# Per-head marker write ahead of the Pool engine's causal masking in the layers phase

A Trainium2 kernel in raw Bass, reviewed for correctness before it was run.

## The reference

~~~python
import numpy as np
import jax
import jax.numpy as jnp
def _softmax(x, axis=-1):
    return jax.nn.softmax(x, axis=axis)
def _gelu(x):
    return jax.nn.gelu(x, approximate=True)
def _silu(x):
    return jax.nn.silu(x)
def _sigmoid(x):
    return jax.nn.sigmoid(x)
def _layernorm(x, axis=-1, eps=1e-05):
    m = jnp.mean(x, axis=axis, keepdims=True)
    v = jnp.var(x, axis=axis, keepdims=True)
    return (x - m) / jnp.sqrt(v + eps)
def _scatter_add(tgt, idx, src, axis=0):
    return tgt.at[idx].add(src)
def _segment_sum(src, seg, n):
    return jax.ops.segment_sum(src, seg, n)
kernel_name = 'mk_prb_d1_jaxref_r4_f2e13b'
def setup_inputs(seed: int=0):
    np.random.seed(seed)
    _w = jnp.asarray
    def _L0_attn_setup():
        import jax, jax.numpy as jnp
        import numpy as np
        N_HEADS = 16
        ROPE_BASE = 10000.0
        def _rope(x):
            B, L, H, Dh = x.shape
            half = Dh // 2
            inv_freq = 1.0 / ROPE_BASE ** (jnp.arange(0, half, dtype=jnp.float32) / half)
            ang = jnp.arange(L, dtype=jnp.float32)[:, None] * inv_freq[None, :]
            cos = jnp.concatenate([jnp.cos(ang), jnp.cos(ang)], axis=-1).astype(x.dtype)
            sin = jnp.concatenate([jnp.sin(ang), jnp.sin(ang)], axis=-1).astype(x.dtype)
            cos = cos[None, :, None, :]
            sin = sin[None, :, None, :]
            x1, x2 = (x[..., :half], x[..., half:])
            rot = jnp.concatenate([-x2, x1], axis=-1)
            return x * cos + rot * sin
        key = jax.random.key(seed)
        k1, k2, k3 = jax.random.split(key, 3)
        B, L, D = (2, 512, 256)
        x = jax.random.normal(k1, (B, L, D), dtype=jnp.float32)
        w_qkv = jax.random.normal(k2, (3 * D, D), dtype=jnp.float32) * D ** (-0.5)
        w_out = jax.random.normal(k3, (D, D), dtype=jnp.float32) * D ** (-0.5)
        return {'x': x, 'w_qkv': w_qkv, 'w_out': w_out}
    _L0_attn_in = _L0_attn_setup()
    def _L0_ffn_setup():
        import jax, jax.numpy as jnp
        import numpy as np
        DIM = 256
        DEPTH = 2
        HEADS = 8
        DIM_HEAD = 64
        WINDOW = 128
        INNER = HEADS * DIM_HEAD
        HID = int(DIM * 4 * 2 / 3)
        B, N = (2, 2048)
        QK_SCALE = 8.0
        def shift_token(t):
            t1, t2 = jnp.split(t, 2, axis=-1)
            t2 = jnp.pad(t2, ((0, 0), (1, 0), (0, 0)))[:, :-1]
            return jnp.concatenate([t1, t2], axis=-1)
        def l2norm(t):
            return t / jnp.clip(jnp.linalg.norm(t, axis=-1, keepdims=True), 1e-12)
        def rotate_half(x):
            x1, x2 = jnp.split(x, 2, axis=-1)
            return jnp.concatenate([-x2, x1], axis=-1)
        def rotary_xpos(q, k):
            n = q.shape[-2]
            half_idx = jnp.arange(0, DIM_HEAD, 2, dtype=jnp.float32)
            inv_freq = 1.0 / 10000.0 ** (half_idx / DIM_HEAD)
            t = jnp.arange(n, dtype=jnp.float32)
            freqs = t[:, None] * inv_freq[None, :]
            freqs = jnp.concatenate([freqs, freqs], axis=-1)
            base = (half_idx + 0.4 * DIM_HEAD) / (1.4 * DIM_HEAD)
            power = (t - n // 2) / float(WINDOW // 2)
            scale = base[None, :] ** power[:, None]
            scale = jnp.concatenate([scale, scale], axis=-1)
            cos, sin = (jnp.cos(freqs), jnp.sin(freqs))
            q = q * cos * scale + rotate_half(q) * sin * scale
            k = k * cos / scale + rotate_half(k) * sin / scale
            return (q, k)
        def local_attention(q, k, v):
            b, h, n, d = q.shape
            w = n // WINDOW
            bq = q.reshape(b, h, w, WINDOW, d) * QK_SCALE
            bk = k.reshape(b, h, w, WINDOW, d)
            bv = v.reshape(b, h, w, WINDOW, d)
            def look_around(t):
                p = jnp.pad(t, ((0, 0), (0, 0), (1, 0), (0, 0), (0, 0)))
                return jnp.concatenate([p[:, :, :w], p[:, :, 1:]], axis=3)
            bk, bv = (look_around(bk), look_around(bv))
            bt = jnp.arange(n).reshape(w, WINDOW)
            btp = jnp.pad(bt, ((1, 0), (0, 0)), constant_values=-1)
            btk = jnp.concatenate([btp[:w], btp[1:]], axis=1)
            sim = jnp.einsum('bhwid,bhwjd->bhwij', bq, bk)
            i = bt[:, :, None]
            j = btk[:, None, :]
            mask = (i < j) | (i > j + WINDOW) | (j == -1)
            sim = jnp.where(mask, -jnp.finfo(sim.dtype).max, sim)
            attn = jax.nn.softmax(sim, axis=-1)
            out = jnp.einsum('bhwij,bhwjd->bhwid', attn, bv)
            return out.reshape(b, h, n, d)
        def _layer(x, wqkv, qs, ksc, wo, lg, lb, w1, b1, w2, b2):
            b, n, _ = x.shape
            h = shift_token(x)
            qkv = h @ wqkv
            q, k, v = jnp.split(qkv, 3, axis=-1)
            to_heads = lambda t: t.reshape(b, n, HEADS, DIM_HEAD).transpose(0, 2, 1, 3)
            q, k, v = (to_heads(q), to_heads(k), to_heads(v))
            q = l2norm(q) * qs
            k = l2norm(k) * ksc
            q, k = rotary_xpos(q, k)
            o = local_attention(q, k, v)
            o = o.transpose(0, 2, 1, 3).reshape(b, n, INNER)
            x = x + o @ wo
            h = shift_token(x)
            mu = h.mean(-1, keepdims=True)
            var = h.var(-1, keepdims=True)
            h = (h - mu) / jnp.sqrt(var + 1e-05) * lg + lb
            h = h @ w1 + b1
            a, g = jnp.split(h, 2, axis=-1)
            h = a * jax.nn.gelu(g, approximate=False)
            x = x + h @ w2 + b2
            return x
        key = jax.random.key(seed)
        ks = jax.random.split(key, 6)
        return {'x': jax.random.normal(ks[0], (B, N, DIM), jnp.float32), 'wqkv': jax.random.normal(ks[1], (DEPTH, DIM, 3 * INNER), jnp.float32) * 0.02, 'q_scale': jnp.ones((DEPTH, DIM_HEAD), jnp.float32), 'k_scale': jnp.ones((DEPTH, DIM_HEAD), jnp.float32), 'wo': jax.random.normal(ks[2], (DEPTH, INNER, DIM), jnp.float32) * 0.02, 'ln_g': jnp.ones((DEPTH, DIM), jnp.float32), 'ln_b': jnp.zeros((DEPTH, DIM), jnp.float32), 'w1': jax.random.normal(ks[3], (DEPTH, DIM, 2 * HID), jnp.float32) * 0.02, 'b1': jnp.zeros((DEPTH, 2 * HID), jnp.float32), 'w2': jax.random.normal(ks[4], (DEPTH, HID, DIM), jnp.float32) * 0.02, 'b2': jnp.zeros((DEPTH, DIM), jnp.float32)}
    _L0_ffn_in = _L0_ffn_setup()
    _d = {'L0_attn_x': _L0_attn_in['x'], 'L0_attn_w_qkv': _L0_attn_in['w_qkv'], 'L0_attn_w_out': _L0_attn_in['w_out'], 'L0_ffn_wqkv': _L0_ffn_in['wqkv'], 'L0_ffn_q_scale': _L0_ffn_in['q_scale'], 'L0_ffn_k_scale': _L0_ffn_in['k_scale'], 'L0_ffn_wo': _L0_ffn_in['wo'], 'L0_ffn_ln_g': _L0_ffn_in['ln_g'], 'L0_ffn_ln_b': _L0_ffn_in['ln_b'], 'L0_ffn_w1': _L0_ffn_in['w1'], 'L0_ffn_b1': _L0_ffn_in['b1'], 'L0_ffn_w2': _L0_ffn_in['w2'], 'L0_ffn_b2': _L0_ffn_in['b2']}
    _x0 = _d['L0_attn_x']
    _d['L0_attn_x'] = jax.random.normal(jax.random.fold_in(jax.random.key(seed), 1), (16, 512, 256), dtype=_x0.dtype)
    del _x0
    return _d
def reference(L0_attn_x, L0_attn_w_qkv, L0_attn_w_out, L0_ffn_wqkv, L0_ffn_q_scale, L0_ffn_k_scale, L0_ffn_wo, L0_ffn_ln_g, L0_ffn_ln_b, L0_ffn_w1, L0_ffn_b1, L0_ffn_w2, L0_ffn_b2):
    def _L0_attn_ref(x, w_qkv, w_out):
        import jax, jax.numpy as jnp
        import numpy as np
        N_HEADS = 16
        ROPE_BASE = 10000.0
        def _rope(x):
            B, L, H, Dh = x.shape
            half = Dh // 2
            inv_freq = 1.0 / ROPE_BASE ** (jnp.arange(0, half, dtype=jnp.float32) / half)
            ang = jnp.arange(L, dtype=jnp.float32)[:, None] * inv_freq[None, :]
            cos = jnp.concatenate([jnp.cos(ang), jnp.cos(ang)], axis=-1).astype(x.dtype)
            sin = jnp.concatenate([jnp.sin(ang), jnp.sin(ang)], axis=-1).astype(x.dtype)
            cos = cos[None, :, None, :]
            sin = sin[None, :, None, :]
            x1, x2 = (x[..., :half], x[..., half:])
            rot = jnp.concatenate([-x2, x1], axis=-1)
            return x * cos + rot * sin
        B, L, D = x.shape
        H = N_HEADS
        Dh = D // H
        qkv = jnp.einsum('bld,ed->ble', x, w_qkv)
        q, k, v = jnp.split(qkv, 3, axis=-1)
        q = q.reshape(B, L, H, Dh)
        k = k.reshape(B, L, H, Dh)
        v = v.reshape(B, L, H, Dh)
        q = _rope(q)
        k = _rope(k)
        scale = 1.0 / jnp.sqrt(jnp.asarray(Dh, dtype=x.dtype))
        scores = jnp.einsum('blhd,bmhd->bhlm', q, k) * scale
        attn = jax.nn.softmax(scores, axis=-1)
        out = jnp.einsum('bhlm,bmhd->blhd', attn, v).reshape(B, L, D)
        return jnp.einsum('bld,ed->ble', out, w_out)
    def _L0_ffn_ref(x, wqkv, q_scale, k_scale, wo, ln_g, ln_b, w1, b1, w2, b2):
        import jax, jax.numpy as jnp
        import numpy as np
        DIM = 256
        DEPTH = 2
        HEADS = 8
        DIM_HEAD = 64
        WINDOW = 128
        INNER = HEADS * DIM_HEAD
        HID = int(DIM * 4 * 2 / 3)
        B, N = (2, 2048)
        QK_SCALE = 8.0
        def shift_token(t):
            t1, t2 = jnp.split(t, 2, axis=-1)
            t2 = jnp.pad(t2, ((0, 0), (1, 0), (0, 0)))[:, :-1]
            return jnp.concatenate([t1, t2], axis=-1)
        def l2norm(t):
            return t / jnp.clip(jnp.linalg.norm(t, axis=-1, keepdims=True), 1e-12)
        def rotate_half(x):
            x1, x2 = jnp.split(x, 2, axis=-1)
            return jnp.concatenate([-x2, x1], axis=-1)
        def rotary_xpos(q, k):
            n = q.shape[-2]
            half_idx = jnp.arange(0, DIM_HEAD, 2, dtype=jnp.float32)
            inv_freq = 1.0 / 10000.0 ** (half_idx / DIM_HEAD)
            t = jnp.arange(n, dtype=jnp.float32)
            freqs = t[:, None] * inv_freq[None, :]
            freqs = jnp.concatenate([freqs, freqs], axis=-1)
            base = (half_idx + 0.4 * DIM_HEAD) / (1.4 * DIM_HEAD)
            power = (t - n // 2) / float(WINDOW // 2)
            scale = base[None, :] ** power[:, None]
            scale = jnp.concatenate([scale, scale], axis=-1)
            cos, sin = (jnp.cos(freqs), jnp.sin(freqs))
            q = q * cos * scale + rotate_half(q) * sin * scale
            k = k * cos / scale + rotate_half(k) * sin / scale
            return (q, k)
        def local_attention(q, k, v):
            b, h, n, d = q.shape
            w = n // WINDOW
            bq = q.reshape(b, h, w, WINDOW, d) * QK_SCALE
            bk = k.reshape(b, h, w, WINDOW, d)
            bv = v.reshape(b, h, w, WINDOW, d)
            def look_around(t):
                p = jnp.pad(t, ((0, 0), (0, 0), (1, 0), (0, 0), (0, 0)))
                return jnp.concatenate([p[:, :, :w], p[:, :, 1:]], axis=3)
            bk, bv = (look_around(bk), look_around(bv))
            bt = jnp.arange(n).reshape(w, WINDOW)
            btp = jnp.pad(bt, ((1, 0), (0, 0)), constant_values=-1)
            btk = jnp.concatenate([btp[:w], btp[1:]], axis=1)
            sim = jnp.einsum('bhwid,bhwjd->bhwij', bq, bk)
            i = bt[:, :, None]
            j = btk[:, None, :]
            mask = (i < j) | (i > j + WINDOW) | (j == -1)
            sim = jnp.where(mask, -jnp.finfo(sim.dtype).max, sim)
            attn = jax.nn.softmax(sim, axis=-1)
            out = jnp.einsum('bhwij,bhwjd->bhwid', attn, bv)
            return out.reshape(b, h, n, d)
        def _layer(x, wqkv, qs, ksc, wo, lg, lb, w1, b1, w2, b2):
            b, n, _ = x.shape
            h = shift_token(x)
            qkv = h @ wqkv
            q, k, v = jnp.split(qkv, 3, axis=-1)
            to_heads = lambda t: t.reshape(b, n, HEADS, DIM_HEAD).transpose(0, 2, 1, 3)
            q, k, v = (to_heads(q), to_heads(k), to_heads(v))
            q = l2norm(q) * qs
            k = l2norm(k) * ksc
            q, k = rotary_xpos(q, k)
            o = local_attention(q, k, v)
            o = o.transpose(0, 2, 1, 3).reshape(b, n, INNER)
            x = x + o @ wo
            h = shift_token(x)
            mu = h.mean(-1, keepdims=True)
            var = h.var(-1, keepdims=True)
            h = (h - mu) / jnp.sqrt(var + 1e-05) * lg + lb
            h = h @ w1 + b1
            a, g = jnp.split(h, 2, axis=-1)
            h = a * jax.nn.gelu(g, approximate=False)
            x = x + h @ w2 + b2
            return x
        for l in range(DEPTH):
            x = _layer(x, wqkv[l], q_scale[l], k_scale[l], wo[l], ln_g[l], ln_b[l], w1[l], b1[l], w2[l], b2[l])
        return x
    x = L0_attn_x
    xn = _layernorm(x, axis=-1)
    x = x + _L0_attn_ref(xn, L0_attn_w_qkv, L0_attn_w_out) + _L0_ffn_ref(xn, L0_ffn_wqkv, L0_ffn_q_scale, L0_ffn_k_scale, L0_ffn_wo, L0_ffn_ln_g, L0_ffn_ln_b, L0_ffn_w1, L0_ffn_b1, L0_ffn_w2, L0_ffn_b2)
    return x
_drawn_inputs = setup_inputs
def setup_inputs(seed=0):
    import zlib
    import numpy as np
    out = dict(_drawn_inputs(seed))
    spreads = {'L0_ffn_q_scale': (1.0, 0.6),
     'L0_ffn_k_scale': (1.0, 0.6),
     'L0_ffn_ln_g': (1.0, 0.6),
     'L0_ffn_ln_b': (0.0, 0.8),
     'L0_ffn_b1': (0.0, 0.8),
     'L0_ffn_b2': (0.0, 0.1)}
    factors = {'L0_ffn_wqkv': 3.031, 'L0_ffn_wo': 2.993}
    for name, (base, spread) in spreads.items():
        noise = np.random.default_rng([zlib.crc32(name.encode()), seed]).standard_normal(out[name].shape)
        drawn = base * np.exp(spread * noise) if base else spread * noise
        out[name] = jnp.asarray(drawn.astype(out[name].dtype))
    for name, factor in factors.items():
        out[name] = (out[name] * factor).astype(out[name].dtype)
    return out
~~~

## The kernel before

This version failed with a data race:

~~~text
RaceCondition: Single-core race (core 0)
WRITE(f_mark_l) without proper synchronization with prior op WRITE(f_mark_l) which is Pool instruction #101, but this WRITE is only synchronized with Pool instructions through #100.
Prior Instruction I-12508 :  PL Memset wait:S[f_free_p2]>=R[Pool_tmp_12505] out=[dt.float32@f_mark_l_set:[[1, 1], [1, 1]]] mode=Const constant=0  update:S[f_l2_seen]++1
Current Instruction I-12514 :  PL Memset wait:S[f_free_p1]>=R[Pool_tmp_12511] out=[dt.float32@f_mark_l_set:[[1, 1], [1, 1]]] mode=Const constant=0  update:S[f_l2_seen]++1
~~~

Parts that the change does not touch are left out, as marked.

~~~python
from contextlib import ExitStack
import numpy as np
import concourse.bass as bass
from concourse import mybir
ALU = mybir.AluOpType
ACT = mybir.ActivationFunctionType
AX = mybir.AxisListType
F32, F16, BF16, I32 = mybir.dt.float32, mybir.dt.float16, mybir.dt.bfloat16, mybir.dt.int32
P = 128
WSCALE = 1024.0
KBOOST = 32.0
EPS = 1e-5
NORM_MIN = 1e-12
MASKED = -1e30
MAGIC = float(0x5F3759DF)
class Signal:
    def __init__(self, sem, name, per):
        self.sem, self.name, self.per, self.seen = sem, name, per, {}
    def up(self, I, n=1):
        self.seen[I.id] = self.seen.get(I.id, 0) + n
        return self.sem, n
    def at(self, I, n):
# ... lines 23 to 27 left out
class Inst:
    def __init__(self, id, par, add, first=False):
        self.id, self.par, self.add, self.first, self.b = id, par, add, first, None
class Section:
    def __init__(self, name, steps, loop=None):
# ... lines 33 to 73 left out
class Phase:
    def __init__(self, nc, ctx, name, counts, pools, sections, tiles_of, outer=1, slow={}):
# ... lines 76 to 80 left out
        self.full = {s: ctx.enter_context(nc.semaphore(f"{name}_full_{s}")) for s in slots}
        self.free = {s: ctx.enter_context(nc.semaphore(f"{name}_free_{s}")) for s in slots}
    def new_signal(self, name):
        s = Signal(self.ctx.enter_context(self.nc.semaphore(f"{self.name}_{name}")), name,
# ... lines 85 to 104 left out
class Walk:
# ... lines 106 to 114 left out
    def body(self, sec, steps, i, layer):
        self.sec, self.i, self.layer = sec, i, layer
        for step in sec.steps:
            kind, I, *args = step
            if kind not in steps:
                continue
            I.b = I.add(i)
            I.local = I.b
            if layer is not None:
# ... lines 124 to 154 left out
def rsqrt(dve, link, v, y, t):
    link(dve.tensor_scalar(t.bitcast(I32), v.bitcast(I32), 1, None, ALU.logical_shift_right))
    link(dve.tensor_scalar(y.bitcast(I32), t.bitcast(I32), -1.0, MAGIC, ALU.mult, ALU.add))
    for _ in range(3):
        link(dve.tensor_tensor(t, y, y, ALU.mult))
        link(dve.scalar_tensor_tensor(t, t, -0.5, v, ALU.mult, ALU.mult))
        link(dve.scalar_tensor_tensor(y, t, 1.5, y, ALU.add, ALU.mult))
def rope_tables(T, H):
    Dh = H
# ... lines 164 to 194 left out
def full_attention_phase(nc, counts, x, w_qkv, w_out, out, attn_res):
    B, T, D = x.shape
    NT, NC = T // P, D // P
    H = 16
    DH = D // H
    HG = 4
    NG = H // HG
    VW = P // HG
    SW = 4 * DH + 2
# ... lines 204 to 207 left out
    order = """T.M2,3,0 T.M2,3,1 T.MV,3,0 B.M1,0 B.M1,1 T.MV,3,1 T.M2,3,2 B.M1,2 T.MV,3,2 T.M2,3,3 B.M1,3 T.MV,3,3
# ... lines 209 to 213 left out
               B.M2,2,3 B.MV,2,2 A.MS,2 A.SS,3 B.MV,2,3 B.MO,2 A.MS,3"""
    def a(name, par, add, first=False):
        return Inst(name, par, add, first)
    sections = [
        Section("start", woven(order, A=a("A_0", 0, lambda i: 0, True))),
        Section("first", woven(order, B=a("B_0", 0, lambda i: 0), A=a("A_1", 1, lambda i: 1))
                + woven(order, B=a("B_1", 1, lambda i: 1), T=a("T_0", 0, lambda i: 0), A=a("A_2", 0, lambda i: 2))),
        Section("pairs", woven(order, B=a("B_even", 0, lambda i: i * 2), T=a("T_odd", 1, lambda i: i * 2 - 1),
                               A=a("A_odd", 1, lambda i: i * 2 + 1))
                + woven(order, B=a("B_odd", 1, lambda i: i * 2 + 1), T=a("T_even", 0, lambda i: i * 2),
                        A=a("A_even", 0, lambda i: i * 2 + 2)), loop=(1, B // 2 - 1)),
        Section("end", woven(order, B=a("B_14", 0, lambda i: last - 1), T=a("T_13", 1, lambda i: last - 2),
                             A=a("A_15", 1, lambda i: last))
# ... lines 227 to 244 left out
    with ExitStack() as ctx:
        def sb(name, shape, dt):
            return ctx.enter_context(nc.sbuf_tensor("m_" + name, shape, dt))
        ph = Phase(nc, ctx, "m", counts, pools, sections, tiles_of)
        psum = {s: ctx.enter_context(nc.psum_tensor("m_" + s, [P, 1024], F32)) for s in pools["pair"]}
        psum |= {s: ctx.enter_context(nc.psum_tensor("m_" + s, [P, 512], F32)) for s in pools["acc"]}
# ... lines 251 to 261 left out
        QT, KT = [[sb(f"{n}{p}", [P, H, T], F16) for p in range(2)] for n in ("QT", "KT")]
# ... lines 263 to 265 left out
        OT = [sb(f"OT{r}", [P, T], F32) for r in range(2)]
# ... lines 267 to 281 left out
        w_loaded, zeroed = [ctx.enter_context(nc.semaphore("m_" + n)) for n in ("w_loaded", "zeroed")]
        w_hi, const_done = [ctx.enter_context(nc.semaphore("m_" + n)) for n in ("w_hi", "const_done")]
        sp_held = ctx.enter_context(nc.semaphore("m_sp_held"))
        w_lo, ident_done = [ctx.enter_context(nc.semaphore("m_" + n)) for n in ("w_lo", "ident_done")]
# ... lines 286 to 432 left out
        def _(dve):
# ... lines 434 to 464 left out
            def ln_rsqrt(I, link):
                link(dve.tensor_scalar(var[:], mv[:, :, 1], EPS, None, ALU.add))
                rsqrt(dve, link, var[:], rstd[:], tmp[:])
            def ln_apply(I, link):
# ... lines 469 to 534 left out
            def mp(I):
                dve.wait_ge(*w.is_full("MP"))
                dve.wait_ge(*res_stored.at(I, 0))
                dve.scalar_tensor_tensor(res[:].rearrange("p t d -> p (t d)"), psum[w.slot("MP")][:, :], 1 / WSCALE,
                                         xin[I.par][:].rearrange("p t d -> p (t d)"), ALU.mult, ALU.add)\
                    .then_inc(*w.frees("MP"))
                dve.memset(mark_r[:], 0.0).then_inc(*res_ready.up(I))
            w.run({"LN": ln, "XT": xt, "MQ": mq, "SS": ss, "MS": ms, "M1": m1, "MO": mo, "MT": mt, "MP": mp})
        @block.gpsimd
        def _(pool):
            w = Walk(ph, pool)
            identities(pool, ident_done, (ident, identf))
            def mq(I, t):
                pool.wait_ge(*w.is_drained("MQ", t))
                pool.tensor_tensor(rc[t % 2][:], rc[t % 2][:], rs[t % 2][:], ALU.add).then_inc(*summed.up(I))
            w.run({"MQ": mq})
        @block.sync
# ... lines 552 to 580 left out
def layers_phase(nc, counts, wqkv, q_scale, k_scale, wo, ln_g, ln_b, w1, b1, w2, b2, out, attn_res):
    B, T, D = out.shape
    L = wqkv.shape[0]
    NT, NC = T // P, D // P
    W = P
    INNER = wo.shape[1]
    H = 8
    DH = INNER // H
    NP_ = H // 2
    HID = w2.shape[1]
    NF = -(-HID // P)
    TAIL = HID - (NF - 1) * P
    NK = 2 * (NT - 1) * W + W
# ... lines 594 to 599 left out
    RS = 13
    order = """A.XT F.W1,0 A.QK,0 F.W1,1 F.H1,0 A.XR N.LX A.SQ,0 A.QK,1 A.HI,0 F.H1,1 F.W1,2 A.SH,0
               A.SQ,1 A.QK,2 A.HI,1 A.ST,0 F.H1,2 F.W1,3 A.SH,1 A.SQ,2 A.QK,3 A.HI,2 A.ST,1 F.H1,3 F.W1,4 A.SH,2 F.W1,5
               F.W2,0 A.HI,3 A.SQ,3 A.SH,3 F.W2,1 A.ST,2 A.ST,3 F.H1,4 F.H1,5
               A.L1,0 A.L1,1 A.L1,2 A.L1,3 A.L1,4 A.L1,5 A.L1,6 A.L1,7 F.W2,2 A.LM N.LN
               A.L2,0 A.L2,1 A.L2,2 A.L2,3 A.PV,0 A.L2,4 A.RD,0 N.LS A.L2,5 A.PV,1 A.RX,0 A.L2,6 A.RD,1 A.OL,0 N.ZB A.L2,7
               A.PV,2 A.RX,1 A.RD,2 A.OL,1 A.PV,3 N.XH A.RX,2 A.WO,0 A.RD,3 A.OL,2 A.WO,1 A.RX,3 A.WO,2 A.OL,3 A.WO,3"""
    a = lambda n, add: Inst(n, 0, add)
    prep = a("prep", lambda i: 0)
    sections = [
        Section("weights", [("WB", prep)]),
        Section("first", woven(order, A=a("A_first", lambda i: 0))),
        Section("second", woven(order, A=a("A_second", lambda i: 1), N=a("N_second", lambda i: 0))),
        Section("rounds", woven(order, A=a("A", lambda i: i), N=a("N", lambda i: i - 1), F=a("F", lambda i: i - 2)), loop=(2, B)),
        Section("last", woven(order, N=a("N_last", lambda i: B - 1), F=a("F_late", lambda i: B - 2))
                + woven(order, F=a("F_last", lambda i: B - 1))),
    ]
    pools = {"pair": ["p0", "p1", "p2", "p3"]}
    def tiles_of(step):
        kind, I, *r = step
        return {
            "WB": lambda: [(("WB",), "pair", 1)],
            "XT": lambda: [(("XT",), "pair", 1)],
            "QK": lambda: [(("QK", *r), "pair", 1), (("V", *r), "pair", 1)],
            "ST": lambda: [(("STa", *r), "pair", 1), (("STb", *r), "pair", 1)],
            "L1": lambda: [(("L1", *r), "pair", 1)],
            "LM": lambda: [(("LM",), "pair", 1)],
            "L2": lambda: [(("L2", *r), "pair", 1)],
            "PV": lambda: [(("PV", *r), "pair", 1)],
            "RD": lambda: [(("RD", *r), "pair", 1)],
            "RX": lambda: [(("RX", *r), "pair", 1)],
            "WO": lambda: [(("WO",), "pair", 1 if r[0] == 0 else None)],
            "XH": lambda: [(("XH",), "pair", 1)],
            "W1": lambda: [(("W1", *r), "pair", 1)],
            "W2": lambda: [(("W2",), "pair", 1 if r[0] == 0 else None)],
        }.get(kind, lambda: [])()
    with ExitStack() as ctx:
        def sb(name, shape, dt):
            return ctx.enter_context(nc.sbuf_tensor("f_" + name, shape, dt))
        ph = Phase(nc, ctx, "f", counts, pools, sections, tiles_of, outer=L, slow={"QK": 2.5})
        psum = {s: ctx.enter_context(nc.psum_tensor("f_" + s, [P, 1024], F32)) for s in pools["pair"]}
        wq_h, wq_l = sb("wq_h", [P, NC, 3 * INNER], F16), sb("wq_l", [P, NC, 3 * INNER], F16)
        wo_h, wo_l = sb("wo_h", [P, NP_, D], F16), sb("wo_l", [P, NP_, D], F16)
        w1_h, w1_l = sb("w1_h", [P, NC, 2 * HID], F16), sb("w1_l", [P, NC, 2 * HID], F16)
        w2_h, w2_l = sb("w2_h", [P, NF, D], F16), sb("w2_l", [P, NF, D], F16)
        cos_t, sin_t = sb("cos", [P, NT, 2, DH], F32), sb("sin", [P, NT, 2, DH], F32)
        qk_scale, lng, lnb = sb("qk_scale", [P, 2, DH], F32), sb("lng", [P, NC], F32), sb("lnb", [P, NC], F32)
        b1_t, bias, b2_t = sb("b1", [P, 2, NF], F32), sb("bias", [P, 2, NF], F32), sb("b2", [P, D], F32)
        is_last = sb("is_last", [P, 1], F32)
        ident, identb, identf = sb("ident", [P, P], F16), sb("identb", [P, P], BF16), sb("identf", [P, P], F32)
        masks, mask0, sel = sb("masks", [P, 2, P], BF16), sb("mask0", [P, 2, P], BF16), sb("sel", [P, H, P], BF16)
        ones = sb("ones", [P, 32], F32)
        zeros = sb("zeros", [P, P], BF16)
        xs = sb("xs", [P, NT, D], F32)
        xT_h, xT_l = sb("xT_h", [P, NC, T + 2], F16), sb("xT_l", [P, NC, T + 2], F16)
        u = [sb(f"u{r}", [P, 2 * INNER], F32) for r in range(2)]
        bt, sq = sb("bt", [P, 2 * INNER], F32), sb("sq", [P, 2 * INNER], F32)
        ss, rn, rt = sb("ss", [P, 2 * H], F32), sb("rn", [P, 2 * H], F32), sb("rt", [P, 2 * H], F32)
        qst, khh, kll = [[sb(f"{n}{r}", [P, H, 2 * DH], F16) for r in range(2)] for n in ("qst", "khh", "kll")]
        qkt = sb("qkt", [P, 3, H, T], F16)
        QT, KH, KL = qkt[:, 0], qkt[:, 1], qkt[:, 2]
        vl = sb("vl", [P, NT, INNER], F32)
        negm, mT = sb("negm", [P, NT, H], BF16), sb("mT", [P, T], BF16)
        Pl = [sb(f"Pl{r}", [P, NK], F32) for r in range(4)]
        od = [sb(f"od{r}", [P, 2, T], F32) for r in range(2)]
        den, rden = sb("den", [P, NT, 2], F32), sb("rden", [P, NT, 2], F32)
        X = [sb(f"X{r}", [P, NT, 2, DH], F32) for r in range(2)]
        o = [sb(f"o{r}", [P, T], F32) for r in range(2)]
        oT_h, oT_l = sb("oT_h", [P, NP_, T], F16), sb("oT_l", [P, NP_, T], F16)
        x1, x1s, xb = sb("x1", [P, NT, D], F32), sb("x1s", [P, NT, D // 2], F32), sb("xb", [P, NT, D], F32)
        stats, mv = sb("stats", [P, NT, 2, 6], F32), sb("mv", [P, NT, 2], F32)
        var, rstd, tmp = sb("var", [P, NT], F32), sb("rstd", [P, NT], F32), sb("tmp", [P, NT], F32)
        xh = sb("xh", [P, NT, D], F32)
        xhT_h, xhT_l = sb("xhT_h", [P, NC, T], F16), sb("xhT_l", [P, NC, T], F16)
        G, hp_ = [[sb(f"{n}{r}", [P, T], F32) for r in range(2)] for n in ("G", "hp")]
        hT_h, hT_l = sb("hT_h", [P, NF, T], F16), sb("hT_l", [P, NF, T], F16)
        ar, xr = sb("ar", [P, NT, D], F32), sb("xr", [P, NT, D], F32)
        mark_v, mark_p = sb("mark_v", [1, 1], F32), sb("mark_p", [1, 1], F32)
        mark_l = sb("mark_l", [1, 1], F32)
        mark_x, mark_h = sb("mark_x", [1, 1], F32), sb("mark_h", [1, 1], F32)
        flat = qkt[:].rearrange("p a h t -> p (a h t)").bitcast(F32)
        n_q = NC * 3 * INNER
        st_q = flat[:, 0:n_q].rearrange("p (c n) -> p c n", c=NC)
        st_1 = flat[:, n_q:n_q + NC * 2 * HID].rearrange("p (c n) -> p c n", c=NC)
        st_2 = hT_h[:].rearrange("p f t -> p (f t)").bitcast(F32).rearrange("p (f n) -> p f n", f=NF)
        st_o = u[0][:].rearrange("p (f n) -> p f n", f=NP_)
        S = ph.new_signal
        w_loaded, w_hi, w_lo, w1_scaled, tables_done = S("w_loaded"), S("w_hi"), S("w_lo"), S("w1_scaled"), S("tables_done")
        x_loaded, xT_h_ready, sq_ready, q_link = S("x_loaded"), S("xT_h_ready"), S("sq_ready"), S("q_link")
        bt_used, u_ready, hi_ready, lo_link, stack_ready = S("bt_used"), S("u_ready"), S("hi_ready"), S("lo_link"), S("stack_ready")
        den_link, x_ready, oT_h_ready, oT_l_ready = S("den_link"), S("x_ready"), S("oT_h_ready"), S("oT_l_ready")
        x1_ready, shifted, ar_loaded, xb_ready, z_ready = S("x1_ready"), S("shifted"), S("ar_loaded"), S("xb_ready"), S("z_ready")
        ln_link, xh_ready, xhT_h_ready = S("ln_link"), S("xh_ready"), S("xhT_h_ready")
        g_ready, hh_ready, hl_ready, y_stored = S("g_ready"), S("hh_ready"), S("hl_ready"), S("y_stored")
        q_lo_ready, hs_ready, masked, l2_seen = S("q_lo_ready"), S("hs_ready"), S("masked"), S("l2_seen")
        xT_ready, xhT_ready, xr_loaded = S("xT_ready"), S("xhT_ready"), S("xr_loaded")
        sp_held = ctx.enter_context(nc.semaphore("f_sp_held"))
        const_done, mask_zero, mask_done = [ctx.enter_context(nc.semaphore("f_" + n)) for n in ("const_done", "mask_zero", "mask_done")]
        N_CONST, N_MASK = 7, 9
        out_v = out.rearrange("b (t p) d -> b p t d", p=P)
        res_v = attn_res.rearrange("b (t p) d -> b p t d", p=P)
        block = ctx.enter_context(nc.Block())
        def layer_inst(layer):
            I = Inst("layer", 0, None)
            I.b = layer
            return I
        def rows(f):
            return P if f < NF - 1 else TAIL
        def hidden(g, f):
            return slice(g * HID + f * P, g * HID + f * P + rows(f))
        @block.tensor
        def _(pe):
            w = Walk(ph, pe, B)
            pe.wait_ge(const_done, N_CONST)
            pe.wait_ge(mask_done, N_MASK)
            def weight_bias(I):
                K = layer_inst(w.layer)
                pe.wait_ge(*w_loaded.at(K, w_loaded.per))
                pe.wait_ge(*w.is_free("WB"))
                for g in range(2):
                    for f in range(NF):
                        for c in range(NC):
                            mm = pe.matmul(psum[w.slot("WB")][0:rows(f), g * NF + f:g * NF + f + 1],
                                           st_1[:, c, hidden(g, f)], lnb[:, c:c + 1], start=(c == 0), stop=(c == NC - 1))
                mm.then_inc(*w.fills("WB"))
                pe.wait_ge(*w_lo.at(K, 4))
                pe.wait_ge(*tables_done.at(K, 4))
            def to_columns(key, src, ready):
                pe.wait_ge(*ready)
                pe.wait_ge(*w.is_free(key))
                for c in range(NC):
                    for t in range(NT):
                        mm = pe.transpose(psum[w.slot(key)][:, c * T + t * P:c * T + (t + 1) * P],
                                          src[:, t, c * P:(c + 1) * P], identf[:])
                mm.then_inc(*w.fills(key))
            def xt(I):
                to_columns("XT", xs, x_loaded.at(I, 16))
            def qk(I, t):
                pe.wait_ge(*xT_ready.at(I, 1))
                for key, cols in (("QK", (0, INNER)), ("V", (2 * INNER,))):
                    pe.wait_ge(*w.is_free(key, t))
                    for i, n0 in enumerate(cols):
                        for c in range(NC):
                            at = slice(t * P + 1 - c, (t + 1) * P + 1 - c)
                            for k, (a_, b_) in enumerate(((xT_h, wq_h), (xT_h, wq_l), (xT_l, wq_h))):
                                mm = pe.matmul(psum[w.slot(key, t)][:, i * INNER:(i + 1) * INNER], a_[:, c, at],
                                               b_[:, c, n0:n0 + INNER], start=(c == 0 and k == 0), stop=(c == NC - 1 and k == 2))
                    mm.then_inc(*w.fills(key, t))
            def st(I, t):
                r = t % 2
                for key, ready, parts in (("STa", q_lo_ready, (qst, khh)), ("STb", stack_ready, (kll,))):
                    pe.wait_ge(*ready.at(I, t + 1))
                    pe.wait_ge(*w.is_free(key, t))
                    ps = psum[w.slot(key, t)][:, :].bitcast(F16)
                    for i, m in enumerate(parts):
                        for h in range(H):
                            mm = pe.transpose(ps[:, (i * H + h) * P:(i * H + h + 1) * P], m[r][:, h, :], ident[:])
                    mm.then_inc(*w.fills(key, t))
            def l1(I, h):
                w.wait(w.is_drained("STa", NT - 1), w.is_free("L1", h))
                ps = psum[w.slot("L1", h)]
                for n in range(NT):
                    lo = 1 if n == 0 else 0
                    pe.matmul(ps[:, 2 * n * W:2 * (n + 1) * W], identb[:], (mask0 if n == 0 else masks)[:].rearrange("p a k -> p (a k)"),
                              start=True, stop=False, skip_group_check=True)
                    mm = pe.matmul(ps[:, (2 * n + lo) * W:2 * (n + 1) * W], QT[:, h, n * W:(n + 1) * W],
                                   KH[:, h, (n - 1 + lo) * W:(n + 1) * W], start=False, stop=True, skip_group_check=True)
                mm.then_inc(*w.fills("L1", h))
            def lm(I):
                w.wait(w.is_drained("L1", H - 1), w.is_free("LM"))
                ps = psum[w.slot("LM")][:, :].bitcast(BF16)
                for t in range(NT):
# ... lines 772 to 784 left out
            def pv(I, hp):
                pe.wait_ge(*masked.at(I, 2 * (2 * hp + 2)))
                pe.wait_ge(*w.is_free("PV", hp))
                ps = psum[w.slot("PV", hp)]
# ... lines 789 to 855 left out
        def _(act):
            w = Walk(ph, act, B)
            act.wait_ge(const_done, N_CONST)
            def weight_hi(I):
                K = layer_inst(w.layer)
# ... lines 861 to 917 left out
            def h1(I, f):
# ... lines 919 to 921 left out
                act.wait_ge(*hh_ready.now(I))
                act.activation(hp_[f % 2][0:n, :], hp_[f % 2][0:n, :], ACT.Copy, scale=1 / WSCALE).then_inc(*hs_ready.up(I))
            with act.Fori(0, L) as layer:
                w.run({"WB": weight_hi, "XT": xt, "QK": qk, "HI": hi, "ST": st, "LM": lm, "L2": l2, "PV": pv, "OL": ol,
                       "XH": xh_, "W1": w1_, "H1": h1}, layer)
        @block.vector
        def _(dve):
# ... lines 929 to 940 left out
            def weights(I):
                K = layer_inst(w.layer)
                dve.wait_ge(*w_loaded.at(K, w_loaded.per))
                dve.wait_ge(*w.is_full("WB"))
                wb = psum[w.slot("WB")][:, 0:2 * NF].rearrange("p (g f) -> p g f", g=2)
                dve.tensor_tensor(bias[:, :, 0:NF - 1], wb[:, :, 0:NF - 1], b1_t[:, :, 0:NF - 1], ALU.add)
                dve.tensor_tensor(bias[0:TAIL, :, NF - 1], wb[0:TAIL, :, NF - 1], b1_t[0:TAIL, :, NF - 1], ALU.add)\
                    .then_inc(*w.frees("WB"))
                for c in range(NC):
# ... lines 950 to 978 left out
            def qk(I, t):
# ... lines 980 to 983 left out
                dve.wait_ge(*sq_ready.at(I, t + 1))
                link(dve.tensor_reduce(ss[:], sq[:].rearrange("p (h d) -> p h d", d=DH), AX.X, ALU.add))
                link(dve.tensor_scalar(ss[:], ss[:], (NORM_MIN * WSCALE) ** 2, None, ALU.max))
                if t >= 2:
                    dve.wait_ge(*q_lo_ready.at(I, t - 1))
                dve.tensor_tensor(u[t % 2][:].rearrange("p (i h d) -> p i h d", i=2, h=H),
                                  ps[:, :].rearrange("p (i h d) -> p i h d", i=2, h=H),
# ... lines 991 to 1014 left out
            def rd(I, hp):
                dve.wait_ge(*w.is_full("RD", hp))
                dve.tensor_reduce(den[:], psum[w.slot("RD", hp)][:, 0:T].rearrange("p (t i e r) -> p t i e r", t=NT, i=2, e=2)[:, :, :, :, 0],
                                  AX.X, ALU.add).then_inc(*w.frees("RD", hp))
                dve.wait_ge(*w.is_drained("RD", hp))
                dve.reciprocal(rden[:], den[:]).then_inc(*den_link.up(I))
# ... lines 1021 to 1029 left out
            def wo_(I, c):
# ... lines 1031 to 1036 left out
                dve.scalar_tensor_tensor(x1[:].rearrange("p t d -> p (t d)"), psum[w.slot("WO")][:, :], 1 / WSCALE,
                                         xr[:].rearrange("p t d -> p (t d)"), ALU.mult, ALU.add).then_inc(*w.frees("WO"))
                dve.memset(mark_v[:], 0.0).then_inc(*x1_ready.up(I))
            def zb(I):
                dve.wait_ge(*xb_ready.at(I, 1))
                dve.wait_ge(*ar_loaded.at(I, 16))
                dve.scalar_tensor_tensor(xb[:].rearrange("p t d -> p (t d)"), ar[:].rearrange("p t d -> p (t d)"), is_last[:, 0:1],
                                         xb[:].rearrange("p t d -> p (t d)"), ALU.mult, ALU.add).then_inc(*z_ready.up(I))
            def ln(I):
                def link(ins):
                    ins.then_inc(*ln_link.up(I))
                    dve.wait_ge(*ln_link.now(I))
                dve.wait_ge(*shifted.at(I, 32))
                for t in range(NT):
                    dve.bn_stats(stats[:, t, 0, :], x1[:, t, 0:D // 2])
                    ins = dve.bn_stats(stats[:, t, 1, :], x1s[:, t, :])
                link(ins)
                dve.memset(mark_v[:], 0.0)
                for t in range(NT):
                    ins = dve.bn_aggr(mv[:, t, :], stats[:, t].rearrange("p a s -> p (a s)"))
                link(ins)
                link(dve.tensor_scalar(var[:], mv[:, :, 1], EPS, None, ALU.add))
                rsqrt(dve, link, var[:], rstd[:], tmp[:])
                for t in range(NT):
                    for i, src in enumerate((x1[:, t, 0:D // 2], x1s[:, t, :])):
                        ins = dve.tensor_scalar(xh[:, t, i * (D // 2):(i + 1) * (D // 2)], src, mv[:, t, 0:1], rstd[:, t:t + 1],
                                                ALU.subtract, ALU.mult)
                ins.then_inc(*xh_ready.up(I))
            def xh_(I):
                dve.wait_ge(*xhT_h_ready.at(I, 1))
                dve.tensor_tensor(xhT_l[:].rearrange("p c t -> p (c t)"), psum[w.slot("XH")][:, :],
                                  xhT_h[:].rearrange("p c t -> p (c t)"), ALU.subtract).then_inc(*w.frees("XH"))
                dve.memset(mark_h[:], 0.0).then_inc(*xhT_ready.up(I))
            def w1_(I, f):
                n = rows(f)
                if f >= 2:
                    dve.wait_ge(*hl_ready.at(I, f - 1))
                dve.wait_ge(*g_ready.at(I, f + 1))
                dve.scalar_tensor_tensor(hp_[f % 2][0:n, :], psum[w.slot("W1", f)][0:n, 0:T], bias[0:n, 0, f:f + 1],
                                         G[f % 2][0:n, :], ALU.add, ALU.mult).then_inc(*w.frees("W1", f))
            def w2_(I, part):
                if part < 2:
                    return
                dve.wait_ge(*w.is_full("W2"))
                dve.wait_ge(*z_ready.at(I, 1))
                dve.scalar_tensor_tensor(xb[:].rearrange("p t d -> p (t d)"), psum[w.slot("W2")][:, :], 1 / WSCALE,
                                         xb[:].rearrange("p t d -> p (t d)"), ALU.mult, ALU.add).then_inc(*w.frees("W2"))
            with dve.Fori(0, L) as layer:
                w.run({"WB": weights, "XT": xt, "QK": qk, "SH": sh, "L1": l1, "RD": rd, "RX": rx, "OL": ol, "WO": wo_,
                       "LN": ln, "ZB": zb, "XH": xh_, "W1": w1_, "W2": w2_}, layer)
        @block.gpsimd
        def _(pool):
            w = Walk(ph, pool, B)
            mats = (ident, identb, identf, sel, masks, mask0)
            for m in mats:
                pool.memset(m[:], 0.0).then_inc(mask_zero, 1)
            pool.wait_ge(mask_zero, len(mats))
            for m in (ident, identb, identf):
                pool.affine_select(out=m[:], in_=m[:], compare_op=ALU.not_equal, fill=1.0, base=0,
                                   pattern=[[-1, P]], channel_multiplier=1).then_inc(mask_done, 1)
            pool.affine_select(out=sel[:], in_=sel[:], compare_op=ALU.not_equal, fill=1.0, base=0,
                               pattern=[[-1, H], [0, P]], channel_multiplier=1).then_inc(mask_done, 1)
            pool.affine_select(out=masks[:, 0, :], in_=masks[:, 0, :], compare_op=ALU.is_ge, fill=MASKED, base=0,
                               pattern=[[1, P]], channel_multiplier=-1).then_inc(mask_done, 1)
            pool.memset(mask0[:, 0, :], MASKED).then_inc(mask_done, 1)
            for m in (masks, mask0):
                pool.affine_select(out=m[:, 1, :], in_=m[:, 1, :], compare_op=ALU.is_ge, fill=MASKED, base=0,
                                   pattern=[[-1, P]], channel_multiplier=1).then_inc(mask_done, 1)
            pool.memset(mark_p[:], 0.0).then_inc(mask_done, 1)
            def qk(I, t):
                r = t % 2
                pool.wait_ge(*w.is_drained("QK", t))
                pool.tensor_tensor(u[r][:], u[r][:], bt[:], ALU.add).then_inc(*bt_used.up(I))
                pool.wait_ge(*bt_used.now(I))
                pool.wait_ge(*q_link.at(I, RS * (t + 1)))
                pool.tensor_tensor(u[r][:].rearrange("p (h d) -> p h d", d=DH), u[r][:].rearrange("p (h d) -> p h d", d=DH),
                                   rn[:].unsqueeze(2).to_broadcast([P, 2 * H, DH]), ALU.mult).then_inc(*u_ready.up(I))
            def sq_(I, t):
                r = t % 2
                pool.wait_ge(*hi_ready.at(I, t + 1))
                pool.tensor_tensor(qst[r][:, :, DH:2 * DH], u[r][:, 0:INNER].rearrange("p (h d) -> p h d", h=H),
                                   qst[r][:, :, 0:DH], ALU.subtract).then_inc(*q_lo_ready.up(I))
            def h1(I, f):
                n = rows(f)
                pool.wait_ge(*hs_ready.at(I, f + 1))
                pool.tensor_tensor(hT_l[0:n, f, :], hp_[f % 2][0:n, :], hT_h[0:n, f, :], ALU.subtract).then_inc(*hl_ready.up(I))
            def l2(I, h):
                pool.wait_ge(*w.is_drained("L2", h))
                pool.memset(mark_l[:], 0.0).then_inc(*l2_seen.up(I))
                own = Pl[h % 4][:].rearrange("p (j k) -> p j k", k=W)[:, 0:2 * NT - 1:2, :]
                nxt = Pl[h % 4][:].rearrange("p (j k) -> p j k", k=W)[:, 1:2 * NT - 1:2, :]
                pool.affine_select(out=own, in_=own, compare_op=ALU.is_ge, fill=0.0, base=0,
                                   pattern=[[0, NT], [1, W]], channel_multiplier=-1).then_inc(*masked.up(I))
                pool.affine_select(out=nxt, in_=nxt, compare_op=ALU.is_ge, fill=0.0, base=0,
                                   pattern=[[0, NT - 1], [-1, W]], channel_multiplier=1).then_inc(*masked.up(I))
            def ls(I):
                pool.wait_ge(*x1_ready.at(I, 1))
                pool.wait_ge(*y_stored.at(I, 0))
                pool.tensor_tensor(xb[:], x1[:], b2_t[:].unsqueeze(1).to_broadcast([P, NT, D]), ALU.add).then_inc(*xb_ready.up(I))
            with pool.Fori(0, L) as layer:
                w.run({"QK": qk, "SQ": sq_, "H1": h1, "L2": l2, "LS": ls}, layer)
        @block.sync
        def _(sp):
            hold = lambda at: stop(sp, at, sp_held)
            w = Walk(ph, sp, B)
            ph.start_credits(sp)
            def weights(I):
                K = layer_inst(w.layer)
                layer = w.layer
                done = Inst("layer_before", 0, None)
                done.b = layer * B
                hold(y_stored.at(done, 0))
                sp.wait_ge(const_done, N_CONST)
                def load(dst, src):
                    sp.dma_start(dst, src, allow_slow_non_contiguous=True).then_inc(*w_loaded.up(K, 16))
                for c in range(NC):
                    load(st_1[:, c, :], w1[layer][c * P:(c + 1) * P, :])
                load(lnb[:], ln_b[layer].rearrange("(c p) -> p c", p=P))
                load(lng[:], ln_g[layer].rearrange("(c p) -> p c", p=P))
                for g in range(2):
                    load(b1_t[:, g, 0:NF - 1], b1[layer][g * HID:g * HID + (NF - 1) * P].rearrange("(f p) -> p f", p=P))
                    load(b1_t[0:TAIL, g, NF - 1:NF], b1[layer][g * HID + (NF - 1) * P:(g + 1) * HID].rearrange("(p o) -> p o", o=1))
                load(st_q, wqkv[layer].rearrange("(c p) n -> p c n", p=P))
                load(st_o, wo[layer].rearrange("(c p) n -> p c n", p=P))
                load(st_2[:, 0:NF - 1, :], w2[layer][0:(NF - 1) * P, :].rearrange("(f p) n -> p f n", p=P))
                load(st_2[0:TAIL, NF - 1, :], w2[layer][(NF - 1) * P:HID, :])
                load(cos_t[:], cos_d.rearrange("(t p) i d -> p t i d", p=P))
                load(sin_t[:], sin_d.rearrange("(t p) i d -> p t i d", p=P))
                load(qk_scale[:, 0, :], q_scale[layer].partition_broadcast(P))
                load(qk_scale[:, 1, :], k_scale[layer].partition_broadcast(P))
                load(b2_t[:], b2[layer].partition_broadcast(P))
                load(is_last[:], last_only_d[layer].partition_broadcast(P))
            def xt(I):
                hold(xT_ready.before(I, 1))
                sp.dma_start(xs[:], out_v[I.local]).then_inc(*x_loaded.up(I, 16))
            def xr_(I):
                hold(x1_ready.before(I, 1))
                sp.dma_start(xr[:], out_v[I.local]).then_inc(*xr_loaded.up(I, 16))
            def lx(I):
                hold(x1_ready.at(I, 1))
                hold(xh_ready.before(I, 1))
                sp.dma_start(x1s[1:P, :, :], x1[0:P - 1, :, D // 2:D]).then_inc(*shifted.up(I, 16))
                sp.dma_start(x1s[0:1, 1:NT, :], x1[P - 1:P, 0:NT - 1, D // 2:D]).then_inc(*shifted.up(I, 16))
                hold(z_ready.before(I, 1))
                sp.dma_start(ar[:], res_v[I.local]).then_inc(*ar_loaded.up(I, 16))
            def w2_(I, part):
                if part < 2:
                    return
                hold(w.is_drained("W2"))
                sp.dma_start(out_v[I.local], xb[:]).then_inc(*y_stored.up(I, 16))
            with sp.Fori(0, L) as layer:
                w.run({"WB": weights, "XT": xt, "XR": xr_, "LX": lx, "W2": w2_}, layer)
            end = Inst("after", 0, None)
            end.b = L * B
            hold(y_stored.at(end, 0))
    return ph.measured()
def program(nc, counts, x, w_qkv, w_out, wqkv, q_scale, k_scale, wo, ln_g, ln_b, w1, b1, w2, b2, out):
    attn_res = nc.dram_tensor("attn_res", x.shape, F32, kind="Internal").ap()
    found = full_attention_phase(nc, counts, x, w_qkv, w_out, out, attn_res)
    return found | layers_phase(nc, counts, wqkv, q_scale, k_scale, wo, ln_g, ln_b, w1, b1, w2, b2, out, attn_res)
_INS = ["L0_attn_x", "L0_attn_w_qkv", "L0_attn_w_out", "L0_ffn_wqkv", "L0_ffn_q_scale", "L0_ffn_k_scale", "L0_ffn_wo",
        "L0_ffn_ln_g", "L0_ffn_ln_b", "L0_ffn_w1", "L0_ffn_b1", "L0_ffn_w2", "L0_ffn_b2"]
_TRANSPOSED = ("L0_attn_w_qkv", "L0_attn_w_out")
def kernel(**inputs):
    import concourse.bacc as bacc
    from concourse.bass_utils import run_bass_kernel_spmd
    arrays = {n: np.ascontiguousarray(inputs[n].T if n in _TRANSPOSED else inputs[n]) for n in _INS}
    def build(counts):
        nc = bacc.Bacc("TRN2", target_bir_lowering=False, num_devices=1)
        args = [nc.dram_tensor("in_" + n, arrays[n].shape, mybir.dt.from_np(arrays[n].dtype), kind="ExternalInput").ap()
                for n in _INS]
        out = nc.dram_tensor("out", arrays["L0_attn_x"].shape, F32, kind="ExternalOutput").ap()
# ... lines 1209 to 1214 left out
~~~

## The change

In the layers phase, Pool zeroes the masked parts of each head's exponentiated scores `Pl` with two `affine_select` instructions. A small marker instruction in front of them takes the wait for the scores to be evacuated. This version gives `mark_l` one column per head, so the markers of successive heads no longer write the same word. It also makes the marker a one-element add from the constant `mark_p` and drops the `l2_seen` signal.

~~~diff
--- before.py
+++ after.py
@@ -674,9 +674,9 @@
         G, hp_ = [[sb(f"{n}{r}", [P, T], F32) for r in range(2)] for n in ("G", "hp")]
         hT_h, hT_l = sb("hT_h", [P, NF, T], F16), sb("hT_l", [P, NF, T], F16)
         ar, xr = sb("ar", [P, NT, D], F32), sb("xr", [P, NT, D], F32)
         mark_v, mark_p = sb("mark_v", [1, 1], F32), sb("mark_p", [1, 1], F32)
-        mark_l = sb("mark_l", [1, 1], F32)
+        mark_l = sb("mark_l", [1, H], F32)
         mark_x, mark_h = sb("mark_x", [1, 1], F32), sb("mark_h", [1, 1], F32)
         flat = qkt[:].rearrange("p a h t -> p (a h t)").bitcast(F32)
         n_q = NC * 3 * INNER
         st_q = flat[:, 0:n_q].rearrange("p (c n) -> p c n", c=NC)
@@ -690,9 +690,9 @@
         den_link, x_ready, oT_h_ready, oT_l_ready = S("den_link"), S("x_ready"), S("oT_h_ready"), S("oT_l_ready")
         x1_ready, shifted, ar_loaded, xb_ready, z_ready = S("x1_ready"), S("shifted"), S("ar_loaded"), S("xb_ready"), S("z_ready")
         ln_link, xh_ready, xhT_h_ready = S("ln_link"), S("xh_ready"), S("xhT_h_ready")
         g_ready, hh_ready, hl_ready, y_stored = S("g_ready"), S("hh_ready"), S("hl_ready"), S("y_stored")
-        q_lo_ready, hs_ready, masked, l2_seen = S("q_lo_ready"), S("hs_ready"), S("masked"), S("l2_seen")
+        q_lo_ready, hs_ready, masked = S("q_lo_ready"), S("hs_ready"), S("masked")
         xT_ready, xhT_ready, xr_loaded = S("xT_ready"), S("xhT_ready"), S("xr_loaded")
         sp_held = ctx.enter_context(nc.semaphore("f_sp_held"))
         const_done, mask_zero, mask_done = [ctx.enter_context(nc.semaphore("f_" + n)) for n in ("const_done", "mask_zero", "mask_done")]
         N_CONST, N_MASK = 7, 9
@@ -1121,9 +1121,9 @@
                 pool.wait_ge(*hs_ready.at(I, f + 1))
                 pool.tensor_tensor(hT_l[0:n, f, :], hp_[f % 2][0:n, :], hT_h[0:n, f, :], ALU.subtract).then_inc(*hl_ready.up(I))
             def l2(I, h):
                 pool.wait_ge(*w.is_drained("L2", h))
-                pool.memset(mark_l[:], 0.0).then_inc(*l2_seen.up(I))
+                pool.tensor_tensor(mark_l[:, h:h + 1], mark_p[:], mark_p[:], ALU.add)
                 own = Pl[h % 4][:].rearrange("p (j k) -> p j k", k=W)[:, 0:2 * NT - 1:2, :]
                 nxt = Pl[h % 4][:].rearrange("p (j k) -> p j k", k=W)[:, 1:2 * NT - 1:2, :]
                 pool.affine_select(out=own, in_=own, compare_op=ALU.is_ge, fill=0.0, base=0,
                                    pattern=[[0, NT], [1, W]], channel_multiplier=-1).then_inc(*masked.up(I))
~~~

## The check

The check is the build for the chip, then a run in the instruction-level simulator with its race detector on. The run must end, and the outputs must be finite and agree with the reference within bounds. The ways it can end:

A. it passes
B. a data race: two accesses to the same memory (SBUF, PSUM or DRAM) that nothing orders, a PSUM bank conflict among them
C. a semaphore race: a wait that different increments can meet, or an increment or clear that is not ordered with a wait and can change what the wait sees
D. deadlock or hang: instructions wait on each other for ever, whether the build finds the cycle, the simulator stops, or the run times out
E. NaN or inf turns up in an output or on the way
F. wrong values: finite, but they differ from the reference by more than the check allows
G. a read of memory that was never written or still holds another tile's data, or an access out of bounds
H. the build refuses the kernel: no space, an operand or instruction that the hardware rules do not allow, or a check of the builder such as low-precision accumulation
I. the chip stops the program with an error

## The review, before the run

**The reported race.** Head 0 and head 1 both wrote the single word of `mark_l`. At head 1, Pool had proof of its own completions only through #100, while head 0's marker was #101. The wait on `L2` drained orders Pool after ACT. It does not order Pool after Pool's own previous marker.

**Write after write within a round.** The marker now writes `mark_l[:, h:h+1]` for h = 0..7, in a tile of shape `[1, H]` with H = 8. The eight words are disjoint and in bounds. `bn_aggr` into `mv[:, t, :]` already writes neighbouring words back to back without a wait.

**Write after write across rounds.** Column h is written once per round, over 16 rounds and 2 layers, so 32 times. The new marker carries no increment, so something later must cover it.
- Before the next round's `L2`, Pool runs four `qk` steps, each with `pool.wait_ge(*bt_used.now(I))` on its own increment. Satisfying it proves everything earlier on Pool complete, and the detector's "through #100" wording counts that way.
- A second path goes through `masked`. `pv` for hp = 3 waits for 16, PE's next `L2` follows that, and Pool waits for ACT to drain it.
- The layer boundary is covered by the same `qk` waits.

**Read of `mark_p`.** Its only visible writer is the prologue line `pool.memset(mark_p[:], 0.0).then_inc(mask_done, 1)`, so it is initialised. Pool itself does not wait on `mask_done`. PE does, for N_MASK = 9: three identities, `sel`, `masks`, the `mask0` memset, two selects and `mark_p`. All PE work that Pool depends on follows. The first round's `bt_used.now` waits also lie between the memset and the first marker. The whole Pool block is shown and writes `mark_p` nowhere else, so later reads conflict with nothing.

**Does the marker still hold the selects back?** The wait precedes the marker in Pool's stream, and both `affine_select` instructions follow it. `qk` already puts the same kind of drained wait in front of a Pool `tensor_tensor`, so the instruction form is proven in this kernel.

**Removing `l2_seen`.** Its one visible use was the deleted `then_inc`. A leftover wait in an omitted part would break the build, but none is visible.

**`masked` counts.** There are two increments per head, both from Pool in order. `pv` waits for `2 * (2 * hp + 2)`, that is 4, 8, 12, 16, against 16 per round. These are unchanged and match.

**Masked regions.** NK is 7·128. `own` takes blocks 0, 2, 4, 6 and `nxt` takes 1, 3, 5, so they are disjoint and cover all of `Pl`. `own` keeps query ≥ key. `nxt` keeps key ≥ query, matching `i > j + WINDOW` being masked. Fill 0 after the exponential is correct. Unmasked future logits can be large through the xpos factor, at most about 12 per dimension inside a window. A rough estimate leaves the exponent below fp32 overflow.

**Reuse of `Pl[h % 4]`.** Head 4 overwrites head 0's buffer after `PV,0` in the order. PE's `pv` waited on `masked`, so an ACT wait on that product also covers Pool's selects. ACT's `l2` is not shown.

**Space and operands.** `mark_l` grows by 28 bytes per partition. The phase uses about 201,000 bytes of the roughly 208 KiB that the Trainium skill's SBUF page gives as usable. All three marker operands are `[1, 1]` fp32 in SBUF on partition 0.

**Deadlock.** No wait is added, and the removed signal had no visible waiter.

**Least trusted place.** The earlier run stopped at the second head of the first round. Everything after it, especially ACT's hidden refill of `Pl` at head 4 and `PV`'s first wait on `masked`, was not reached by that run. The changed lines themselves close.

A 0.72, B 0.11, C 0.03, D 0.03, E 0.02, F 0.05, G 0.01, H 0.02, I 0.01

Forecast: A

## The result

The version passed the check.

## Why

**The reported pair.** The earlier run decides this place. It named two Pool Memsets of `f_mark_l` that wrote the same single word, the later one ordered with Pool only through #100 while the earlier was #101. Between two `l2` steps, `pool.wait_ge(*w.is_drained("L2", h))` brings news of ACT's progress, not of Pool's own last marker. Now `mark_l[:, h:h+1]` in a `[1, H]` tile gives eight heads eight disjoint words, so neighbouring markers no longer touch the same bytes.

A slip to two columns, `h % 2`, would have left the fault in place. In the `order` string `A.PV,0` comes after `A.L2,3`, so by the visible lines nothing tells Pool at head 2 that its marker at head 0 is complete. Not run.

**The same column in a later round.** The marker no longer has an increment, and the old one had no visible waiter, so a later Pool increment that is waited for must cover it.
- Each round has four `qk` steps before its `L2` steps, and each contains `pool.wait_ge(*bt_used.now(I))` on Pool's own add. That add follows every marker of the round before.
- A second path runs through `masked`. `pv` waits for `2 * (2 * hp + 2)`, so 16 at `hp` = 3, and the next round's `L2` on PE comes after it.

Without any such later wait, the column per head would have moved the race from neighbouring heads to neighbouring rounds, with or without the marker's own increment. Not run.

**The read of `mark_p`.** The marker now has an input, which the memset did not. `pool.memset(mark_p[:], 0.0).then_inc(mask_done, 1)` fills it in the prologue. That is the ninth `mask_done` increment: 3 + 1 + 1 + 1 + 2 + 1 = 9 = `N_MASK`, and PE waits for all nine. The first `bt_used.now` wait also lies between this memset and the first marker. With the ninth increment kept but the memset gone, the add would read bytes never written, which the simulator fills with NaN. Not run.

**The masking itself.** Both `affine_select` instructions still stand behind the marker in Pool's stream, so the drained wait still precedes them. `own` covers blocks 0, 2, 4, 6 of `Pl` and `nxt` covers 1, 3, 5, so they do not overlap. Each head gives two `masked` increments, which matches the waits of 4, 8, 12 and 16.

**Removing `l2_seen`.** The deleted `then_inc` was its only visible use. The build passed, so no omitted line that the build ran still refers to the name.

**What is not settled.** The column per head, the add in place of the memset and the removal of the signal came together. The code says the column removes the reported pair, but no run has that part alone. No run shows that the add was needed. ACT's refill of `Pl` and the bodies behind `now` and `is_drained` are left out; for them there is little beyond the pass to go on.

## On a chip

The selects carry no wait of their own and rely on the wait of a marker that touches one partition. The Trainium skill's GPSIMD Engine Reference says consecutive Pool instructions are no barrier between the eight cores, so it remains to be seen on a chip that this wait holds back all of them; nothing shown tests it. How close the chip's exponentials come to the simulator's is also open, and nothing shown compares the two.

## The review in hindsight

The forecast was right. The deciding step was to go past the adjacent markers to the reuse of a column one round later, now without an increment, and to find a Pool wait in between: "Before the next round's `L2`, Pool runs four `qk` steps, each with `pool.wait_ge(*bt_used.now(I))` on its own increment." The new operand was closed by counting the nine `mask_done` increments and by the `bt_used.now` waits between the memset and the first marker.

One claim was stated without being shown. The review says "At head 1 ... head 0's marker was #101" and later "The earlier run stopped at the second head of the first round". Neither is counted out. The tool text gives Pool instruction numbers and the semaphores `f_free_p2` and `f_free_p1`, but no head or round. The first pair of heads in the first round fits: Pool's last `sq_` could then be #100, and PE's `st` waits for it through `q_lo_ready` before any `L2`. The reading is probably right, but the review did not show it. The argument survives, since it needs only two successive markers on one word, but the remark about how far the earlier run had got rests on that reading.

## What to carry to other kernels

When a race report names two writes by one engine to a scratch word, check whether that engine has waited on its own earlier write; a wait on another engine's progress may say nothing about it. Giving each step its own word removes the adjacent conflict, but then find the next reuse of each word and the wait that lies between. When a compute instruction's increment is dropped, look for a later increment on a compute instruction of the same engine that the next access to those bytes waits for, directly or through another engine. When a constant write becomes an operation with inputs, check that those inputs are filled first and that a wait orders the fill before the read.
